# A change to a kernel

A Trainium2 kernel in raw Bass. Each change is traced through the code before it is run; then its result is given, and at the end why.

## The inputs

From the reference program:

~~~python
kernel_name = 'mk_adaln_ffn_d1_seqx_r4_41c87e'
~~~

The reference program's inputs, by name, type and shape:

~~~text
x: float32 [8, 512, 256]
itok_BxS_0_999: int32 [8, 512]
itok_BxS_0_4: int32 [8, 512]
cond_512: float32 [8, 128]
cond_64: float32 [8, 64]
fside_Bx32_0: float32 [8, 32]
mask_BxS_ik0: int32 [8, 512]
L0_cond_pw_g: float32 [250, 256]
L0_cond_pw_b: float32 [250, 256]
L0_cond_cp_g: float32 [5, 256]
L0_cond_cp_b: float32 [5, 256]
L0_cond_tm_g: float32 [5, 256]
L0_cond_tm_b: float32 [5, 256]
L0_cond_ms_g: float32 [3, 256]
L0_cond_ms_b: float32 [3, 256]
L0_cond_mem_W1: float32 [128, 256]
L0_cond_mem_b1: float32 [256]
L0_cond_mem_W2: float32 [256, 256]
L0_cond_mem_b2: float32 [256]
L0_cond_mem_g: float32 [256]
L0_cond_mem_be: float32 [256]
L0_cond_noi_W1: float32 [64, 256]
L0_cond_noi_b1: float32 [256]
L0_cond_noi_W2: float32 [256, 256]
L0_cond_noi_b2: float32 [256]
L0_cond_noi_g: float32 [256]
L0_cond_noi_be: float32 [256]
L0_cond_res_W1: float32 [32, 256]
L0_cond_res_b1: float32 [256]
L0_cond_res_W2: float32 [256, 256]
L0_cond_res_b2: float32 [256]
L0_cond_res_g: float32 [256]
L0_cond_res_be: float32 [256]
L0_cond_int_W1: float32 [1536, 256]
L0_cond_int_b1: float32 [256]
L0_cond_int_W2: float32 [256, 256]
L0_cond_int_b2: float32 [256]
L0_cond_int_g: float32 [256]
L0_cond_int_be: float32 [256]
L0_cond_aw: float32 [6]
L0_ffn_gate_w: float32 [16, 256]
L0_ffn_w1: float32 [16, 128, 256]
L0_ffn_w3: float32 [16, 128, 256]
L0_ffn_w2: float32 [16, 256, 128]
L0_ffn_sw1: float32 [128, 256]
L0_ffn_sw3: float32 [128, 256]
L0_ffn_sw2: float32 [256, 128]
~~~

## The kernel

This version passes the check below. Parts that the changes do not touch are left out, as marked.

~~~python
from contextlib import ExitStack
import numpy as np
import concourse.bass as bass
from concourse import mybir
F32 = mybir.dt.float32
F32R = mybir.dt.float32r
BF16 = mybir.dt.bfloat16
I32 = mybir.dt.int32
ALU = mybir.AluOpType
ACT = mybir.ActivationFunctionType
AX = mybir.AxisListType
P = 128
NB, S, D = 8, 512, 256
T = NB * S
TJ = S // P
KT = D // P
NE, TOPK, HID = 16, 4, 128
EPS = 1e-5
BT = 2
# ... lines 20 to 27 left out
SEL = 64
NC, NM = 5, 3
EW = KT * 2 * HID + D
NLATE = 6
C_ID, C_UP, C_CAP, C_SEL, C_TOK, C_END = 0, 128, 256, 272, 273, 277
def wait_past(eng, sem, value):
    if not isinstance(value, int) or value > 0:
        eng.wait_ge(sem, value)
class Shared:
    pass
def build(nc, x, pw_ids, sel_ids, pw_tab, consts, aw, int_w1, int_w2, int_b1, norm_bc,
# ... lines 39 to 46 left out
    with ExitStack() as whole:
        sems = {}
        def sem(name):
            sems[name] = whole.enter_context(nc.semaphore(name))
            return sems[name]
        def psum(name, shape):
            return whole.enter_context(nc.psum_tensor(name, shape, F32))
        def sb(name, shape, dt=F32):
            return whole.enter_context(nc.sbuf_tensor(name, shape, dt))
# ... lines 56 to 59 left out
        ident = cst[:, C_ID:C_ID + P]
        banks = [psum(f"bank{i}", [P, 512]) for i in range(8)]
        late = wff[:, NE - NLATE:NE, :, :].rearrange("p e h c -> p (e h c)")
        xs = late[:, 0:2 * 8 * S].rearrange("p (h k s) -> p h k s", h=2, k=8)
# ... lines 64 to 69 left out
        g.ident, g.banks, g.xs, g.wff_at = ident, banks, xs, wff_at
# ... lines 71 to 73 left out
def tokens_block(nc, g, sem):
    wff, cst, base, ident, xs = g.wff, g.cst, g.base, g.ident, g.xs
    T0, T1, G0, G1, H0, H1, Y0, Y1 = g.banks
    tb, gb, hb, yb = [T0, T1], [G0, G1], [H0, H1], [Y0, Y1]
    with ExitStack() as ctx:
        def sb(name, shape, dt=F32):
            return ctx.enter_context(nc.sbuf_tensor(name, shape, dt))
        wsh = sb("wsh", [P, 2, EW], F32R)
        wint = sb("wint", [P, 2, 8, D], F32R)
        wout = sb("wout", [P, 2, KT, D], F32R)
        wgate = sb("wgate", [P, 2, KT, NE], F32R)
        tab = sb("tab", [SEL, 4, D], F32R)
        btab = sb("btab", [SEL, D], F32R)
# ... lines 87 to 90 left out
        vbias = sb("vbias", [P, KT, NB])
# ... lines 92 to 94 left out
        xt = sb("xt", [P, TJ, D])
        pid = sb("pid", [P, 2, TJ], I32)
        gt = sb("gt", [P, TJ, 2 * D])
        xh = sb("xh", [P, TJ, D])
        xhT = sb("xhT", [P, KT, S])
        hhT = sb("hhT", [P, KT, S])
        prod = sb("prod", [P, 3, S])
        oh = sb("oh", [SEL, S], F32R)
        ids = sb("ids", [SEL, S], I32)
        st1, st2, st3 = (sb(f"st{i}", [P, TJ, 6]) for i in (1, 2, 3))
# ... lines 105 to 110 stand in the diff
        repl = sb("repl", [P, TJ, 24])
        mask = sb("mask", [P, TJ, NE], BF16)
# ... lines 113 to 125 left out
        sact = sb_at("sact", [P, KT, S])
        ssp = sb_at("ssp", [P, 2, KT, S], F32R)
        pay = [sb_at(f"pay{i}", [P, TJ, ROW]) for i in (0, 1)]
        csp = sb_at("csp", [P, 2, KT, S], F32R)
        ysh = sb_at("ysh", [P, TJ, D])
# ... lines 131 to 151 left out
        s_x, s_ids, s_gt = sem("x_in"), sem("ids_in"), sem("gathered")
        s_pid = [sem("pid_in0"), sem("pid_in1")]
# ... lines 154 to 159 stand in the diff
        s_xh, s_u1, s_u2, s_hh = sem("xhat"), sem("gained"), sem("shifted"), sem("hhat")
        s_xT, s_xhT, s_hhT, s_g = sem("x_turned"), sem("xhat_turned"), sem("hhat_turned"), sem("gains")
        s_xhi, s_xlo, s_xhc, s_hhc = sem("x_hi"), sem("x_lo"), sem("xhat_copied"), sem("hhat_copied")
        s_oh, s_prod, s_phi, s_plo = sem("onehot"), sem("product"), sem("product_hi"), sem("product_lo")
        s_hid, s_silu, s_shi, s_slo = sem("hidden"), sem("hidden_silu"), sem("silu_hi"), sem("silu_lo")
        s_y2, s_c, s_cn, s_cT = sem("second"), sem("centred"), sem("c_rows"), sem("c_turned")
        s_chi, s_clo, s_gate = sem("c_hi"), sem("c_lo"), sem("logits")
        s_top, s_exp, s_rank, s_idx, s_pay = sem("top_step"), sem("exp_done"), sem("ranks"), sem("slots"), sem("row_ready")
        s_sc = [sem("rows_out0"), sem("rows_out1")]
        s_h, s_ss, s_sa, s_ahi, s_alo = sem("shared_h"), sem("shared_silu"), sem("shared_act"), sem("shared_hi"), sem("shared_lo")
        s_ys, s_ysh, s_acc, s_st = sem("shared_y"), sem("shared_out"), sem("sums_begun"), sem("shared_stored")
        s_k, s_pk, s_ak, s_ek = sem("dve_setup"), sem("pool_setup"), sem("act_setup"), sem("pe_setup")
        s_go = sem("wait_held")
        def held(eng):
            eng.sem_inc(s_go, 1)
        def held_wait(eng, sem, value):
            if not isinstance(value, int) or value > 0:
# ... lines 177 to 182 left out
        def _(sp):
# ... lines 184 to 198 left out
            def store_shared(n):
                held_wait(sp, s_ysh, KT * (n + 1))
                sp.dma_start(g.acc_b[0][:, bass.ds(n, 1), :, :].rearrange("p o j d -> p (o j) d"), ysh[:]).then_inc(s_st, 16)
# ... lines 202 to 226 left out
                    sp.dma_start(g.accs[a][T + t * P:T + (t + 1) * P, :], zeros[:]).then_inc(s_acc, 16)
            def back(n, par):
# ... lines 229 to 252 stand in the diff
            pool.memset(ones_bf[:], 1.0).then_inc(s_pk, 1)
            def rstd(rs, ve, s_ve, s_rs, n):
                pool.wait_ge(s_ve, n + 1)
                pool.tensor_tensor(rs[:], ve[:], neghalf[:, 0:TJ], ALU.pow).then_inc(s_rs, 1)
            def gathers(n, par):
                pool.wait_ge(s_pid[par], 8 * (n - par) + 16)
                wait_past(pool, s_hhT, KT * n)
                held(pool)
                for j in range(TJ):
                    pool.indirect_dma_start(gt[:, j, :], None, g.pw_tab,
                                            bass.IndirectOffsetOnAxis(ap=pid[:, par, j:j + 1], axis=0)).then_inc(s_gt, 16)
            def shift(n):
                pool.wait_ge(s_u1, n + 1)
                pool.tensor_tensor(gt[:, :, 0:D], gt[:, :, 0:D], gt[:, :, D:2 * D], ALU.add).then_inc(s_u2, 1)
            def scatter(n, par, first, last):
                if first == 0:
                    pool.wait_ge(s_pay, n + 1)
                    pool.wait_ge(s_idx, n + 1)
                    held(pool)
                for q in range(first, last):
                    j, k = q // TOPK, q % TOPK
                    pool.indirect_dma_start(g.xlist, bass.IndirectOffsetOnAxis(ap=idx[par][:, j, k:k + 1], axis=0),
                                            pay[par][:, j, :], None).then_inc(s_sc[par], 16)
            gathers(0, 0)
            pool.wait_ge(s_pk, 2)
            rstd(rs1, ve1, s_ve1, s_rs1, 0)
            shift(0)
            rstd(rs2, ve2, s_ve2, s_rs2, 0)
# ... lines 281 to 311 stand in the diff
        def _(act):
            def x_hi(n, h):
                if n is not None:
# ... lines 315 to 320 stand in the diff
                act.activation(xhT[:, h, :], tb[h][:], ACT.Copy).then_inc(s_xhc, 1)
            def hh_copy(n, h):
                act.wait_ge(s_hhT, KT * n + h + 1)
                act.activation(hhT[:, h, :], tb[h][:], ACT.Copy).then_inc(s_hhc, 1)
            def p_hi(n, q):
                act.wait_ge(s_prod, 6 * n + q + 1)
                act.activation(xs[:, 0, kslot(q), :], prod[:, q % 3, :], ACT.Copy).then_inc(s_phi, 1)
            def silu(n, h):
                act.wait_ge(s_hid, KT * n + h + 1)
                wait_past(act, s_alo, n)
                wait_past(act, s_ys, KT * n)
                held(act)
                act.activation(sact[:, h, :], hb[h][:], ACT.Silu, bias=vbias[:, h, bass.ds(n, 1)]).then_inc(s_silu, 1)
                act.wait_ge(s_silu, KT * n + h + 1)
                act.activation(ssp[:, 0, h, :], sact[:, h, :], ACT.Copy).then_inc(s_shi, 1)
            def c_hi(n, h):
                act.wait_ge(s_cT, KT * n + h + 1)
                wait_past(act, s_h, 2 * n)
                act.activation(csp[:, 0, h, :], tb[h][:], ACT.Copy).then_inc(s_chi, 1)
            def exps(n):
                act.wait_ge(s_top, TOPS * n + 5)
                act.activation(ex[:], ex[:], ACT.Exp).then_inc(s_exp, 1)
# ... lines 343 to 349 stand in the diff
                act.activation(ssp[:, 0, 0, :], sact[:, 1, :], ACT.Copy).then_inc(s_ahi, 1)
            def shared_out(n):
# ... lines 352 to 359 stand in the diff
            def split_hi_n(n, par):
                s = (par + SETUP_EXPERTS + 1) % 2
                act.wait_ge(s_stage[s], 8 * (n + SETUP_EXPERTS + 1 - s) + 16)
                held(act)
                act.activation(wff[:, bass.ds(n + SETUP_EXPERTS, 1), 0, :].rearrange("p o c -> p (o c)"),
# ... lines 365 to 370 stand in the diff
                for h in range(KT):
                    ins = act.activation(m_h[:, i, h, :], H0[:, (i * KT + h) * 32:(i * KT + h) * 32 + 32], ACT.Silu,
                                         bias=m_cols[:, 0, h, i:i + 1])
# ... lines 374 to 383 stand in the diff
            ins.then_inc(s_ak, 1)
            for q in range(4):
                p_hi(0, q)
            for h in (0, 1):
                hh_copy(0, h)
            act.wait_ge(s_ek, 3)
            act.wait_ge(s_k, K_TAB)
            act.activation(tabhi[:, 0, :], Y0[0:SEL, 0:D], ACT.Copy).then_inc(s_ak, 1)
            act.wait_ge(s_c5, 48)
            act.activation(wgate[:, 0, :, :], rawg[:], ACT.Copy)
            act.activation(wout[:, 0, :, :], rawo[:], ACT.Copy).then_inc(s_ak, 1)
            for q in range(4, 6):
# ... lines 396 to 432 stand in the diff
        def _(pe):
            def three(out, l, r, start=True, stop=True):
                pe.matmul(out, l(0), r(0), start=start, stop=False)
                pe.matmul(out, l(0), r(1), start=False, stop=False)
                return pe.matmul(out, l(1), r(0), start=False, stop=stop)
            def turn(h, src):
                for j in range(TJ):
                    mm = pe.transpose(tb[h][:, j * P:(j + 1) * P], src(j, h), ident)
                return mm
# ... lines 442 to 488 stand in the diff
                    o = yb[j // 2][:, (j % 2) * D:(j % 2 + 1) * D]
                    for k in range(KT):
                        three(o, lambda w: ssp[:, w, k, j * P:(j + 1) * P], lambda w: wout[:, w, k, :],
                              start=(k == 0), stop=False)
                    pe.matmul(o, ones[:], tab[:, 3, :], start=False, stop=True).then_inc(s_y2, 1)
            def logits(n):
                pe.wait_ge(s_chi, KT * (n + 1))
                pe.wait_ge(s_clo, KT * (n + 1))
                for j in range(TJ):
                    for k in range(KT):
# ... lines 499 to 509 stand in the diff
                pe.wait_ge(s_top, TOPS * n + 6)
                pe.matmul(Y1[:, 0:TJ * NE], upper[:], mask[:].rearrange("p j e -> p (j e)"), start=True, stop=False,
                          skip_group_check=True)
                for d in range(1, TJ):
                    pe.matmul(Y1[:, d * NE:TJ * NE], ones_bf[:], mask[:, 0:TJ - d, :].rearrange("p j e -> p (j e)"),
                              start=False, stop=(d == TJ - 1), skip_group_check=True)
                for j in range(TJ):
                    mm = pe.matmul(Y1[:, TJ * NE:(TJ + 1) * NE], ones_bf[:], mask[:, j, :], start=(j == 0),
                                   stop=(j == TJ - 1), skip_group_check=True)
                mm.then_inc(s_rank, 1)
# ... lines 520 to 529 stand in the diff
            for i in range(3):
                for h in range(KT):
                    mm = pe.matmul(H0[:, (i * KT + h) * 32:(i * KT + h) * 32 + 32], m_w1[:, i, h * P:(h + 1) * P],
                                   m_in[:, i, :], start=True, stop=True)
            mm.then_inc(s_ek, 1)
            pe.wait_ge(s_ak, 2)
            for i in range(3):
                for k in range(KT):
                    mm = pe.matmul(H1[32 * i:32 * i + 32, 0:D], m_h[:, i, k, :], m_w2[:, i, k, :],
# ... lines 539 to 546 stand in the diff
                for k in range(KT):
                    mm = pe.matmul(Y0[0:SEL, 0:D], rawtb[:, t, k, :], raw[:, w, k, :], start=(q + k == 0),
                                   stop=(q == 2 and k == KT - 1))
            mm.then_inc(s_ek, 1)
            pe.wait_ge(s_k, K_TAB)
            for q in range(4):
                gains(0, q)
            pe.wait_ge(s_k, K_MLN)
            for k in range(KT):
                mm = pe.transpose(Y1[:, k * 96:(k + 1) * 96], m_b2[0:96, k * P:(k + 1) * P], ident[0:96, 0:96])
# ... lines 557 to 561 left out
            for h in range(KT):
                for i in range(3):
                    for k in range(KT):
                        mm = pe.matmul(H0[:, h * NB:(h + 1) * NB], raw[:, 2 + i, k, h * P:(h + 1) * P], m_t[:, i, k, :],
                                       start=(i + k == 0), stop=(i == 2 and k == KT - 1))
            mm.then_inc(s_ek, 1)
            pe.wait_ge(s_k, K_END)
# ... lines 569 to 599 stand in the diff
                for j in range(TJ):
                    v.bn_stats(st[:, j, :], src(j)).then_inc(s_bn, 1)
                for j in range(TJ):
                    if j == 0:
                        v.wait_ge(s_bn, TJ * (n + 1))
                        held(v)
                    v.bn_aggr(mv[:, j, :], st[:, j, :]).then_inc(s_mv, 1)
                v.wait_ge(s_mv, TJ * (n + 1))
                v.tensor_scalar(ve[:], mv[:, :, 1:2].rearrange("p j o -> p (j o)"), EPS, None, ALU.add).then_inc(s_ve, 1)
# ... lines 609 to 620 stand in the diff
                v.tensor_tensor(gt[:, :, 0:D], gt[:, :, 0:D], xh[:], ALU.mult).then_inc(s_u1, 1)
# ... lines 622 to 632 stand in the diff
                v.tensor_scalar(oh[:], ids[:], cst[0:SEL, C_SEL:C_SEL + 1], None, ALU.is_equal).then_inc(s_oh, 1)
            def x_lo(n, h):
                v.wait_ge(s_xhi, KT * n + h + 1)
                v.tensor_tensor(xs[:, 1, h, :], tb[h][:], xs[:, 0, h, :].bitcast(F32), ALU.subtract).then_inc(s_xlo, 1)
            def product(n, q):
                h = q % 2
                v.wait_ge(s_g, 6 * n + q + 1)
                v.wait_ge(s_xhc if q < 4 else s_hhc, KT * n + h + 1)
                wait_past(v, s_plo, 6 * n + q - 2)
                v.tensor_tensor(prod[:, q % 3, :], gb[q % 2][:], (xhT if q < 4 else hhT)[:, h, :], ALU.mult).then_inc(s_prod, 1)
            def p_lo(n, q):
                v.wait_ge(s_phi, 6 * n + q + 1)
                v.tensor_tensor(xs[:, 1, kslot(q), :], prod[:, q % 3, :], xs[:, 0, kslot(q), :].bitcast(F32),
                                ALU.subtract).then_inc(s_plo, 1)
# ... lines 647 to 649 left out
            def c_stats(n):
                v.wait_ge(s_y2, TJ * (n + 1))
                stats(n, lambda j: yb[j // 2][:, (j % 2) * D:(j % 2 + 1) * D], st3, mv3, ve3, s_bn3, s_mv3, s_ve3)
            def c_rows(n, par):
                for j in range(TJ):
                    v.scalar_tensor_tensor(pay[par][:, j, 0:D], yb[j // 2][:, (j % 2) * D:(j % 2 + 1) * D],
                                           mv3[:, j, 0:1], nbc[:, 0, :], ALU.subtract, ALU.mult).then_inc(s_c, 1)
                v.wait_ge(s_rs3, n + 1)
                v.wait_ge(s_c, TJ * (n + 1))
                for j in range(TJ):
                    v.scalar_tensor_tensor(pay[par][:, j, 0:D], pay[par][:, j, 0:D], rs3[:, j:j + 1], nbc[:, 1, :],
                                           ALU.mult, ALU.add).then_inc(s_cn, 1)
            def c_lo(n, h):
                v.wait_ge(s_chi, KT * n + h + 1)
                v.tensor_tensor(csp[:, 1, h, :], tb[h][:], csp[:, 0, h, :].bitcast(F32), ALU.subtract).then_inc(s_clo, 1)
            def top_first(n):
                v.wait_ge(s_gate, n + 1)
                v.tensor_copy(lg[:, :, 0:NE], Y0[:, 0:TJ * NE].rearrange("p (j e) -> p j e", j=TJ)).then_inc(s_top, 1)
                v.wait_ge(s_top, TOPS * n + 1)
                held(v)
                for j in range(TJ):
                    ins = v.max(top8[:, j, :], lg[:, j, 0:NE])
                ins.then_inc(s_top, 1)
                v.wait_ge(s_top, TOPS * n + 2)
                v.tensor_copy(rep8[:, :, 0:TOPK], top8[:, :, 0:TOPK]).then_inc(s_top, 1)
                v.wait_ge(s_top, TOPS * n + 3)
                held(v)
                for j in range(TJ):
                    ins = v.match_replace(repl[:, j, :], rep8[:, j, :], lg[:, j, :], -BIG)
                ins.then_inc(s_top, 1)
                v.tensor_tensor(ex[:], lg[:, :, 0:NE], top8[:, :, 0:1].broadcast_to((P, TJ, NE)), ALU.subtract).then_inc(s_top, 1)
                v.wait_ge(s_top, TOPS * n + 4)
                v.tensor_scalar(mask[:], repl[:, :, 0:NE], -BIG, None, ALU.is_equal).then_inc(s_top, 1)
            def top_second(n, par):
# ... lines 684 to 696 left out
                v.wait_ge(s_top, TOPS * n + 12)
                held(v)
                v.tensor_tensor(pay[par][:, :, COL_W:COL_W + NE], ex[:],
                                exs[:].rearrange("p (j o) -> p j o", o=1).broadcast_to((P, TJ, NE)), ALU.mult).then_inc(s_pay, 1)
                for j in range(TJ):
                    ins = v.max(slot8[:, j, :], slot[:, j, :])
                ins.then_inc(s_top, 1)
                v.tensor_tensor(base[:], base[:], Y1[:, TJ * NE:(TJ + 1) * NE], ALU.add).then_inc(s_top, 1)
                v.wait_ge(s_top, TOPS * n + 14)
                v.tensor_scalar(idx[par][:], slot8[:, :, 0:TOPK], -1.0, None, ALU.add).then_inc(s_idx, 1)
# ... lines 707 to 713 stand in the diff
            def split_lo(c, w, e, s):
                v.wait_ge(s_split_hi, c + 1)
                v.tensor_tensor(w[:, e, 1, :] if e is not None else w[:, 1, :], stage[:, s, :],
                                (w[:, e, 0, :] if e is not None else w[:, 0, :]).bitcast(F32), ALU.subtract).then_inc(s_split_lo, 1)
            def split_lo_n(n, par):
                s = (par + SETUP_EXPERTS + 1) % 2
                e = bass.ds(n + SETUP_EXPERTS, 1)
                v.wait_ge(s_split_hi, n + SETUP_EXPERTS + 2)
                v.tensor_tensor(wff[:, e, 1, :].rearrange("p o c -> p (o c)"), stage[:, s, :],
                                wff[:, e, 0, :].rearrange("p o c -> p (o c)").bitcast(F32), ALU.subtract).then_inc(s_split_lo, 1)
# ... lines 724 to 738 left out
            k(v.tensor_scalar(w6, awt, tmp[:, 2:3], None, ALU.subtract))
            assert count[0] == K_AWD, count
            k(v.tensor_copy(upper[:], cst[:, C_UP:C_UP + P]))
# ... lines 742 to 748 stand in the diff
            seen()
            k(v.tensor_scalar(w6, w6, tmp[:, 4:5], None, ALU.mult))
            seen()
            v.wait_ge(s_c2, 16)
            for i in range(6):
                ins = v.tensor_scalar(raw[:, i, :, :], raw[:, i, :, :], w6[:, i:i + 1], None, ALU.mult)
# ... lines 755 to 779 left out
            for q in range(2):
                p_lo(0, q)
            h_stats(0)
            v.wait_ge(s_pk, 3)
            k(v.tensor_scalar(m_b2[:], m_b2[:], tmp[0:96, 14:15], tmp[0:96, 1:2], ALU.subtract, ALU.mult))
            assert count[0] == K_MLN, count
            for q in range(2, 4):
# ... lines 787 to 793 stand in the diff
                    ins = v.tensor_scalar(m_t[:, i, kt, :], Y1[:, kt * 96 + 32 * i:kt * 96 + 32 * i + NB],
                                          m_cols[:, 1, kt, i:i + 1], m_cols[:, 2, kt, i:i + 1], ALU.mult, ALU.add)
# ... lines 796 to 798 left out
            for q, src in enumerate((wm[:], raw[:, 0, :, :], raw[:, 1, :, :], raw[:, 5, :, :])):
                ins = v.tensor_tensor(wint[:, 1, KT * q:KT * q + KT, :], src, wint[:, 0, KT * q:KT * q + KT, :].bitcast(F32),
# ... lines 801 to 826 left out
            k(ins)
            assert count[0] == K_END, count
# ... lines 829 to 882 stand in the diff
TOPS = 14
# ... lines 884 to 889 left out
def experts_block(nc, g, sem):
    wff, cst, base, ident = g.wff, g.cst, g.base, g.ident
    X, H, A, Y = g.banks[0:2], g.banks[2:4], g.banks[4:6], g.banks[6:8]
    with ExitStack() as ctx:
        def sb(name, shape, dt=F32):
            return ctx.enter_context(nc.sbuf_tensor(name, shape, dt))
# ... lines 896 to 914 left out
        s_xT, s_xhi, s_xlo = sem("rows_turned"), sem("rows_hi"), sem("rows_lo")
# ... lines 916 to 921 left out
        def held(eng):
            eng.sem_inc(s_go, 1)
# ... lines 924 to 970 left out
        def _(act):
            def step(s, q, on):
# ... lines 973 to 991 left out
        def _(pe):
            pe.wait_ge(s_route, R_ROUTE)
            for q in range(2):
                mm = pe.matmul(A[0][0:1, q * P:(q + 1) * P], route[:, q:q + 1], ident, start=True, stop=True)
            mm.then_inc(s_cols, 1)
            pe.wait_ge(s_table, 1)
            def step(s, q, on):
                if on[0]:
                    n = 2 * RING
                    pe.wait_ge(s_in[q], 16 * (s // n) + 16 if isinstance(s, int) else (16 // n) * (s - q) + 16)
                    for k in range(KT):
                        for t in range(BT):
                            mm = pe.transpose(X[q % 2][:, (k * BT + t) * P:(k * BT + t + 1) * P],
                                              rows[q][:, t, k * P:(k + 1) * P], ident)
                    mm.then_inc(s_xT, 1)
                if on[1]:
# ... lines 1008 to 1010 left out
                    for t in range(BT):
                        for k in range(KT):
                            at = (k * BT + t) * P
                            for x, w in ((0, 0), (0, 1), (1, 0)):
                                mm = pe.matmul(H[i][:, t * 2 * HID:(t + 1) * 2 * HID], xT[i][:, x, at:at + P],
# ... lines 1016 to 1209 left out
~~~

## The check

Each version is built for the chip and then run in the instruction-level simulator with its race detector on. The run must end, and the outputs must be finite and agree with the reference within bounds. A version can fail by a data race, a semaphore race, a deadlock, NaN or inf, wrong values, a read of memory that it has not written, or a refusal by the build. The simulator fills memory that was never written with NaN and refuses most reads of bytes that still belong to an earlier tile.

## Change 1, to the kernel above

~~~diff
--- before.py
+++ after.py
@@ -105,6 +105,7 @@
         mv1, mv2, mv3 = (sb(f"mv{i}", [P, TJ, 2]) for i in (1, 2, 3))
         ve1, ve2, ve3 = (sb(f"ve{i}", [P, TJ]) for i in (1, 2, 3))
         rs1, rs2, rs3 = (sb(f"rs{i}", [P, TJ]) for i in (1, 2, 3))
+        nm1, nm2 = (sb(f"nm{i}", [P, TJ]) for i in (1, 2))
         lg = sb("lg", [P, TJ, 24])
         top8 = sb("top8", [P, TJ, 8])
         rep8 = sb("rep8", [P, TJ, 8])
@@ -154,6 +155,7 @@
         s_c1, s_c2, s_c3, s_c4, s_c5 = (sem(f"setup_in{i}") for i in range(5))
         s_stage = [sem("stage_in0"), sem("stage_in1")]
         s_split_hi, s_split_lo = sem("expert_hi"), sem("expert_lo")
+        s_nm1, s_nm2 = sem("shift1"), sem("shift2")
         s_bn1, s_mv1, s_ve1, s_rs1 = sem("bn1"), sem("mv1"), sem("ve1"), sem("rstd1")
         s_bn2, s_mv2, s_ve2, s_rs2 = sem("bn2"), sem("mv2"), sem("ve2"), sem("rstd2")
         s_bn3, s_mv3, s_ve3, s_rs3 = sem("bn3"), sem("mv3"), sem("ve3"), sem("rstd3")
@@ -229,24 +231,26 @@
                 start_sums(n)
                 c = n + SETUP_EXPERTS + 1
                 load_chunk(c, c - 1, (par + SETUP_EXPERTS + 1) % 2)
-            def step(n, par, front):
+            def step(n, par, front, prev):
                 back(n, par)
+                if prev:
+                    store_shared(n - 1)
                 if front:
                     load_front(n + 2)
                     load_pid(n + 2, par)
-                store_shared(n)
-            step(0, 0, True)
+            step(0, 0, True, False)
             with sp.Fori(0, NB // 2 - 2) as m:
                 for q in (1, 2):
-                    step(2 * m + q, q % 2, True)
-            step(NB - 3, 1, True)
-            step(NB - 2, 0, False)
+                    step(2 * m + q, q % 2, True, True)
+            step(NB - 3, 1, True, True)
+            step(NB - 2, 0, False, True)
             start_sums(NB - 1)
+            store_shared(NB - 2)
             for e in range(NE - NLATE, NE):
                 load_chunk(e + 1, e, (e + 1) % 2)
             store_shared(NB - 1)
             sp.wait_ge(s_acc, 16 * (NACC * BT + NB))
-            sp.wait_ge(s_st, 16 * NB)
+            sp.wait_ge(s_st, 16 * (NB + 1))
         @block.gpsimd
         def _(pool):
             pool.memset(neghalf[:], -0.5).then_inc(s_pk, 1)
@@ -281,31 +285,29 @@
             pool.wait_ge(s_k, K_MVE)
             pool.tensor_tensor(tmp[0:96, 1:2], tmp[0:96, 0:1], neghalf[0:96, 0:1], ALU.pow).then_inc(s_pk, 1)
             gathers(1, 1)
-            def step(n, par, front, prev):
+            def step(n, par, front, prev, ahead):
                 if front:
                     rstd(rs1, ve1, s_ve1, s_rs1, n + 1)
+                    shift(n + 1)
                 if prev:
-                    scatter(n - 1, 1 - par, 0, 6)
-                if front:
-                    shift(n + 1)
+                    scatter(n - 1, 1 - par, 0, 3)
+                if front:
                     rstd(rs2, ve2, s_ve2, s_rs2, n + 1)
                 if prev:
-                    scatter(n - 1, 1 - par, 6, 11)
+                    scatter(n - 1, 1 - par, 3, 12)
                 rstd(rs3, ve3, s_ve3, s_rs3, n)
                 if prev:
-                    scatter(n - 1, 1 - par, 11, 16)
-            step(0, 0, True, False)
-            gathers(2, 0)
+                    scatter(n - 1, 1 - par, 12, 16)
+                if ahead:
+                    gathers(n + 2, par)
+            step(0, 0, True, False, True)
             with pool.Fori(0, NB // 2 - 2) as m:
                 for q in (1, 2):
-                    n = 2 * m + q
-                    step(n, q % 2, True, True)
-                    gathers(n + 2, q % 2)
-            step(5, 1, True, True)
-            gathers(7, 1)
-            step(6, 0, True, True)
-            step(7, 1, False, True)
-            scatter(7, 1, 0, 16)
+                    step(2 * m + q, q % 2, True, True, True)
+            step(NB - 3, 1, True, True, True)
+            step(NB - 2, 0, True, True, False)
+            step(NB - 1, 1, False, True, False)
+            scatter(NB - 1, 1, 0, 16)
             for p in (0, 1):
                 pool.wait_ge(s_sc[p], 16 * TOPK * TJ * (NB // 2))
         @block.scalar
@@ -315,6 +317,19 @@
                     act.wait_ge(s_xT, KT * n + h + 1)
                     wait_past(act, s_hid, KT * n)
                     act.activation(xs[:, 0, h, :], tb[h][:], ACT.Copy).then_inc(s_xhi, 1)
+            def x_norm(n):
+                act.wait_ge(s_nm1, n + 1)
+                wait_past(act, s_xhT, KT * n)
+                held(act)
+                for j in range(TJ):
+                    act.activation(xh[:, j, :], xt[:, j, :], ACT.Identity, bias=nm1[:, j:j + 1],
+                                   scale=rs1[:, j:j + 1]).then_inc(s_xh, 1)
+            def h_norm(n):
+                act.wait_ge(s_nm2, n + 1)
+                held(act)
+                for j in range(TJ):
+                    act.activation(gt[:, j, 0:D], gt[:, j, 0:D], ACT.Identity, bias=nm2[:, j:j + 1],
+                                   scale=rs2[:, j:j + 1]).then_inc(s_hh, 1)
             def xh_copy(n, h):
                 act.wait_ge(s_xhT, KT * n + h + 1)
                 wait_past(act, s_prod, 6 * n)
@@ -343,7 +358,7 @@
             def shared_silu(n):
                 act.wait_ge(s_h, 2 * n + 1)
                 act.wait_ge(s_slo, KT * n + KT)
-                act.activation(sact[:, 0, :], hb[0][:], ACT.Silu).then_inc(s_ss, 1)
+                act.activation(sact[:, 0, :], gb[0][:], ACT.Silu).then_inc(s_ss, 1)
             def shared_hi(n):
                 act.wait_ge(s_sa, n + 1)
                 act.wait_ge(s_y2, TJ * n + TJ)
@@ -352,8 +367,8 @@
                 for b in (0, 1):
                     act.wait_ge(s_ys, 2 * n + b + 1)
                     if b == 0:
-                        wait_past(act, s_st, 16 * n)
-                    act.activation(ysh[:, 2 * b:2 * b + 2, :].rearrange("p j d -> p (j d)"), yb[b][:], ACT.Copy).then_inc(s_ysh, 1)
+                        act.wait_ge(s_st, 16 * (n + 1))
+                    act.activation(ysh[:, 2 * b:2 * b + 2, :].rearrange("p j d -> p (j d)"), gb[b][:], ACT.Copy).then_inc(s_ysh, 1)
             def split_hi(c, dst, s):
                 act.wait_ge(s_stage[s], 16 * (c // 2 + 1))
                 act.activation(dst, stage[:, s, :], ACT.Copy).then_inc(s_split_hi, 1)
@@ -365,6 +380,7 @@
                                stage[:, s, :], ACT.Copy).then_inc(s_split_hi, 1)
             act.wait_ge(s_k, K_AWD)
             act.activation(w6, w6, ACT.Exp).then_inc(s_ak, 1)
+            x_norm(0)
             act.wait_ge(s_ek, 1)
             act.wait_ge(s_c3, 80)
             for i in range(3):
@@ -374,10 +390,12 @@
             ins.then_inc(s_ak, 1)
             act.wait_ge(s_c1, 48)
             act.activation(tabhi[:], rawtab[:], ACT.Copy).then_inc(s_ak, 1)
+            act.sem_inc(s_st, 16)
+            for h in (0, 1):
+                xh_copy(0, h)
             for h in (0, 1):
                 x_hi(0, h)
-            for h in (0, 1):
-                xh_copy(0, h)
+            h_norm(0)
             act.wait_ge(s_k, K_WM)
             for k, src in enumerate((wm[:], raw[:, 0, :, :], raw[:, 1, :, :], raw[:, 5, :, :])):
                 ins = act.activation(wint[:, 0, KT * k:KT * k + KT, :], src, ACT.Copy)
@@ -396,37 +414,43 @@
                 p_hi(0, q)
             for c in range(SETUP_EXPERTS + 1):
                 split_hi(c, wsh[:, 0, :] if c == 0 else wff[:, c - 1, 0, :], c % 2)
-            def step(n, par, front):
-                for h in (0, 1):
-                    silu(n, h)
+            def step(n, front, prev):
+                if prev:
+                    shared_silu(n - 1)
+                    exps(n - 1)
+                    shared_hi(n - 1)
+                if front:
+                    x_norm(n + 1)
+                if prev:
+                    shared_out(n - 1)
+                silu(n, 0)
+                if front:
+                    for h in (0, 1):
+                        xh_copy(n + 1, h)
+                    h_norm(n + 1)
+                silu(n, 1)
                 if front:
                     for h in (0, 1):
                         x_hi(n + 1, h)
-                    for h in (0, 1):
-                        xh_copy(n + 1, h)
-                    for q in (0, 1):
+                    for q in (0, 1, 2, 3):
                         p_hi(n + 1, q)
-                for h in (0, 1):
-                    c_hi(n, h)
-                if front:
-                    for q in (2, 3):
-                        p_hi(n + 1, q)
-                exps(n)
-                shared_silu(n)
-                if front:
                     for h in (0, 1):
                         hh_copy(n + 1, h)
                     for q in (4, 5):
                         p_hi(n + 1, q)
-                shared_hi(n)
-                shared_out(n)
-            step(0, 0, True)
+                for h in (0, 1):
+                    c_hi(n, h)
+            step(0, True, False)
             split_hi_n(0, 0)
             with act.Fori(0, NB // 2 - 1) as m:
                 for q in (1, 2):
-                    step(2 * m + q, q % 2, True)
+                    step(2 * m + q, True, True)
                     split_hi_n(2 * m + q, q % 2)
-            step(NB - 1, 1, False)
+            step(NB - 1, False, True)
+            shared_silu(NB - 1)
+            exps(NB - 1)
+            shared_hi(NB - 1)
+            shared_out(NB - 1)
             for e in range(NE - NLATE, NE):
                 split_hi(e + 1, wff[:, e, 0, :], (e + 1) % 2)
         @block.tensor
@@ -442,47 +466,43 @@
             def turn_x(n):
                 pe.wait_ge(s_x, 16 * (n + 1))
                 for h in (0, 1):
-                    wait_past(pe, s_hhc, KT * (n - 1) + h + 1)
+                    pe.wait_ge(s_xhc, KT * n + h + 1)
                     turn(h, lambda j, h: xt[:, j, h * P:(h + 1) * P]).then_inc(s_xT, 1)
             def turn_xh(n):
                 pe.wait_ge(s_xh, TJ * (n + 1))
                 for h in (0, 1):
-                    pe.wait_ge(s_xhi, KT * n + h + 1)
-                    pe.wait_ge(s_xlo, KT * n + h + 1)
+                    wait_past(pe, s_hhc, KT * (n - 1) + h + 1)
                     turn(h, lambda j, h: xh[:, j, h * P:(h + 1) * P]).then_inc(s_xhT, 1)
             def turn_c(n, par, front):
                 pe.wait_ge(s_cn, TJ * (n + 1))
                 for h in (0, 1):
-                    if front:
-                        pe.wait_ge(s_xhc, KT * (n + 1) + h + 1)
-                    else:
-                        pe.wait_ge(s_hhc, KT * n + h + 1)
+                    pe.wait_ge(s_hhc, KT * (n + 1 if front else n) + h + 1)
                     turn(h, lambda j, h: pay[par][:, j, h * P:(h + 1) * P]).then_inc(s_cT, 1)
             def turn_hh(n):
                 pe.wait_ge(s_hh, TJ * (n + 1))
                 for h in (0, 1):
-                    pe.wait_ge(s_xhc, KT * n + h + 1)
-                    wait_past(pe, s_chi, KT * (n - 1) + h + 1)
-                    wait_past(pe, s_clo, KT * (n - 1) + h + 1)
+                    pe.wait_ge(s_xhi, KT * n + h + 1)
+                    pe.wait_ge(s_xlo, KT * n + h + 1)
                     turn(h, lambda j, h: gt[:, j, h * P:(h + 1) * P]).then_inc(s_hhT, 1)
             def gains(n, q):
                 table, h = (1, 1, 2, 2, 0, 0)[q], q % 2
                 pe.wait_ge(s_oh, n + 1)
-                wait_past(pe, s_prod, 6 * n + q - 1)
+                if q < 2:
+                    wait_past(pe, s_ysh, KT * (n - 1))
+                else:
+                    pe.wait_ge(s_prod, 6 * n + q - 1)
                 pe.matmul(gb[q % 2][:], tab[:, table, h * P:(h + 1) * P], oh[:], start=True, stop=True).then_inc(s_g, 1)
-            def hidden(n):
-                pe.wait_ge(s_phi, 6 * (n + 1))
-                pe.wait_ge(s_plo, 6 * (n + 1))
+            def hidden(n, h):
                 pe.wait_ge(s_xlo, KT * (n + 1))
-                pe.wait_ge(s_xhi, KT * (n + 1))
-                for h in (0, 1):
-                    wait_past(pe, s_ss if h == 0 else s_sa, n)
-                    for k in range(8):
-                        three(hb[h][:], lambda w: wint[:, w, k, h * P:(h + 1) * P], lambda w: xs[:, w, k, :],
-                              start=(k == 0), stop=False)
-                    pe.matmul(hb[h][:], btab[:, h * P:(h + 1) * P], oh[:], start=False, stop=True).then_inc(s_hid, 1)
+                pe.wait_ge(s_plo, 6 * n + 4)
+                for k in (0, 1, 4, 5, 6, 7, 2, 3):
+                    if h == 0 and k == 2:
+                        pe.wait_ge(s_plo, 6 * (n + 1))
+                    three(hb[h][:], lambda w: wint[:, w, k, h * P:(h + 1) * P], lambda w: xs[:, w, k, :],
+                          start=(k == 0), stop=False)
+                pe.matmul(hb[h][:], btab[:, h * P:(h + 1) * P], oh[:], start=False, stop=True).then_inc(s_hid, 1)
             def second(n):
-                wait_past(pe, s_ysh, 2 * n)
+                wait_past(pe, s_idx, n)
                 pe.wait_ge(s_shi, KT * (n + 1))
                 pe.wait_ge(s_slo, KT * (n + 1))
                 for j in range(TJ):
@@ -499,11 +519,11 @@
                         mm = three(Y0[:, j * NE:(j + 1) * NE], lambda w: csp[:, w, k, j * P:(j + 1) * P],
                                    lambda w: wgate[:, w, k, :], start=(k == 0), stop=(k == KT - 1))
                 mm.then_inc(s_gate, 1)
-            def shared_first(n):
-                pe.wait_ge(s_silu, KT * (n + 1))
+            def shared_first(n, after):
+                pe.wait_ge(s_prod, 6 * (after + 1))
                 for i in (0, 1):
                     for k in range(KT):
-                        mm = three(hb[i][:], lambda w: wsh[:, w, k * 2 * HID + i * HID:k * 2 * HID + (i + 1) * HID],
+                        mm = three(gb[i][:], lambda w: wsh[:, w, k * 2 * HID + i * HID:k * 2 * HID + (i + 1) * HID],
                                    lambda w: csp[:, w, k, :], start=(k == 0), stop=(k == KT - 1))
                     mm.then_inc(s_h, 1)
             def ranks(n):
@@ -520,10 +540,9 @@
             def shared_second(n):
                 pe.wait_ge(s_ahi, n + 1)
                 pe.wait_ge(s_alo, n + 1)
-                pe.wait_ge(s_idx, n + 1)
                 for b in (0, 1):
                     for j in (2 * b, 2 * b + 1):
-                        mm = three(yb[b][:, (j % 2) * D:(j % 2 + 1) * D], lambda w: ssp[:, w, 0, j * P:(j + 1) * P],
+                        mm = three(gb[b][:, (j % 2) * D:(j % 2 + 1) * D], lambda w: ssp[:, w, 0, j * P:(j + 1) * P],
                                    lambda w: wsh[:, w, KT * 2 * HID:EW])
                     mm.then_inc(s_ys, 1)
             pe.wait_ge(s_c3, 80)
@@ -539,8 +558,8 @@
                                    start=(k == 0), stop=(k == KT - 1))
             mm.then_inc(s_ek, 1)
             pe.wait_ge(s_c1, 48)
+            turn_xh(0)
             turn_x(0)
-            turn_xh(0)
             pe.wait_ge(s_c4, 32)
             pe.wait_ge(s_k, K_WM)
             for q, (t, w) in enumerate(((0, 0), (1, 1), (2, 5))):
@@ -569,31 +588,38 @@
             pe.wait_ge(s_ak, 6)
             pe.wait_ge(s_split_hi, 1)
             pe.wait_ge(s_split_lo, 1)
-            def step(n, par, front):
-                hidden(n)
+            def step(n, par, front, prev):
+                if prev:
+                    logits(n - 1)
+                    shared_first(n - 1, n)
+                hidden(n, 0)
+                if prev:
+                    ranks(n - 1)
+                    shared_second(n - 1)
+                if front:
+                    turn_xh(n + 1)
+                hidden(n, 1)
                 if front:
                     turn_x(n + 1)
-                    turn_xh(n + 1)
-                    gains(n + 1, 0)
-                    gains(n + 1, 1)
+                    for q in (0, 1):
+                        gains(n + 1, q)
                 second(n)
                 if front:
-                    gains(n + 1, 2)
-                    gains(n + 1, 3)
+                    for q in (2, 3):
+                        gains(n + 1, q)
+                    turn_hh(n + 1)
+                    for q in (4, 5):
+                        gains(n + 1, q)
                 turn_c(n, par, front)
-                logits(n)
-                shared_first(n)
-                if front:
-                    turn_hh(n + 1)
-                    gains(n + 1, 4)
-                    gains(n + 1, 5)
-                ranks(n)
-                shared_second(n)
-            step(0, 0, True)
+            step(0, 0, True, False)
             with pe.Fori(0, NB // 2 - 1) as m:
                 for q in (1, 2):
-                    step(2 * m + q, q % 2, True)
-            step(NB - 1, 1, False)
+                    step(2 * m + q, q % 2, True, True)
+            step(NB - 1, 1, False, True)
+            logits(NB - 1)
+            shared_first(NB - 1, NB - 1)
+            ranks(NB - 1)
+            shared_second(NB - 1)
         @block.vector
         def _(v):
             def stats(n, src, st, mv, ve, s_bn, s_mv, s_ve):
@@ -609,12 +635,10 @@
             def x_stats(n):
                 v.wait_ge(s_x, 16 * (n + 1))
                 stats(n, lambda j: xt[:, j, :], st1, mv1, ve1, s_bn1, s_mv1, s_ve1)
-            def x_norm(n):
+            def x_shift(n):
                 v.wait_ge(s_rs1, n + 1)
-                wait_past(v, s_xhT, KT * n)
-                for j in range(TJ):
-                    v.tensor_scalar(xh[:, j, :], xt[:, j, :], mv1[:, j, 0:1], rs1[:, j:j + 1], ALU.subtract,
-                                    ALU.mult).then_inc(s_xh, 1)
+                v.scalar_tensor_tensor(nm1[:], mv1[:, :, 0:1].rearrange("p j o -> p (j o)"), -1.0, rs1[:], ALU.mult,
+                                       ALU.mult).then_inc(s_nm1, 1)
             def gain(n):
                 v.wait_ge(s_gt, 16 * TJ * (n + 1))
                 v.wait_ge(s_xh, TJ * (n + 1))
@@ -622,11 +646,10 @@
             def h_stats(n):
                 v.wait_ge(s_u2, n + 1)
                 stats(n, lambda j: gt[:, j, 0:D], st2, mv2, ve2, s_bn2, s_mv2, s_ve2)
-            def h_norm(n):
+            def h_shift(n):
                 v.wait_ge(s_rs2, n + 1)
-                for j in range(TJ):
-                    v.tensor_scalar(gt[:, j, 0:D], gt[:, j, 0:D], mv2[:, j, 0:1], rs2[:, j:j + 1], ALU.subtract,
-                                    ALU.mult).then_inc(s_hh, 1)
+                v.scalar_tensor_tensor(nm2[:], mv2[:, :, 0:1].rearrange("p j o -> p (j o)"), -1.0, rs2[:], ALU.mult,
+                                       ALU.mult).then_inc(s_nm2, 1)
             def onehot(n):
                 v.wait_ge(s_ids, 16 * (n + 1))
                 wait_past(v, s_hid, KT * n)
@@ -707,7 +730,7 @@
             def shared_act(n):
                 v.wait_ge(s_ss, n + 1)
                 v.wait_ge(s_h, 2 * n + 2)
-                v.tensor_tensor(sact[:, 1, :], sact[:, 0, :], hb[1][:], ALU.mult).then_inc(s_sa, 1)
+                v.tensor_tensor(sact[:, 1, :], sact[:, 0, :], gb[1][:], ALU.mult).then_inc(s_sa, 1)
             def shared_lo(n):
                 v.wait_ge(s_ahi, n + 1)
                 v.tensor_tensor(ssp[:, 1, 0, :], sact[:, 1, :], ssp[:, 0, 0, :].bitcast(F32), ALU.subtract).then_inc(s_alo, 1)
@@ -742,7 +765,7 @@
             k(v.tensor_scalar(ones[:], cst[0:SEL, C_UP:C_UP + P], 0.0, 1.0, ALU.mult, ALU.add))
             v.wait_ge(s_ak, 1)
             k(v.tensor_reduce(tmp[:, 3:4], w6, AX.X, ALU.add))
-            x_norm(0)
+            x_shift(0)
             gain(0)
             seen()
             k(v.reciprocal(tmp[:, 4:5], tmp[:, 3:4]))
@@ -787,7 +810,7 @@
                 product(0, q)
             for q in range(2, 4):
                 p_lo(0, q)
-            h_norm(0)
+            h_shift(0)
             v.wait_ge(s_ek, 4)
             for i in range(3):
                 for kt in range(KT):
@@ -829,54 +852,64 @@
             seen()
             for c in range(SETUP_EXPERTS + 1):
                 split_lo(c, wsh if c == 0 else wff, None if c == 0 else c - 1, c % 2)
-            def step(n, par, front):
+            def step(n, par, front, prev):
+                if prev:
+                    top_first(n - 1)
                 if front:
                     x_stats(n + 1)
-                    x_norm(n + 1)
+                if prev:
+                    shared_act(n - 1)
+                if front:
+                    x_shift(n + 1)
+                if prev:
+                    shared_lo(n - 1)
+                if front:
                     gain(n + 1)
+                if prev:
+                    top_second(n - 1, 1 - par)
+                if front:
+                    h_stats(n + 1)
                 silu_lo(n, 0)
                 if front:
+                    h_shift(n + 1)
                     onehot(n + 1)
                 silu_lo(n, 1)
                 if front:
                     for h in (0, 1):
                         x_lo(n + 1, h)
-                    h_stats(n + 1)
                     for q in (0, 1):
                         product(n + 1, q)
-                    h_norm(n + 1)
-                c_stats(n)
-                if front:
                     for q in (0, 1):
                         p_lo(n + 1, q)
-                c_rows(n, par)
+                c_stats(n)
                 if front:
                     for q in (2, 3):
                         product(n + 1, q)
+                c_rows(n, par)
+                if front:
+                    for q in (2, 3):
+                        p_lo(n + 1, q)
+                    for q in (4, 5):
+                        product(n + 1, q)
+                if front:
+                    p_lo(n + 1, 4)
                 for h in (0, 1):
                     c_lo(n, h)
                 if front:
-                    for q in (2, 3):
-                        p_lo(n + 1, q)
-                top_first(n)
-                if front:
-                    for q in (4, 5):
-                        product(n + 1, q)
-                shared_act(n)
-                if front:
-                    for q in (4, 5):
-                        p_lo(n + 1, q)
-                shared_lo(n)
-                top_second(n, par)
-                if front and not (isinstance(n, int) and n == 0):
+                    p_lo(n + 1, 5)
+                if front and prev:
                     v.wait_ge(s_sc[1 - par], 8 * TOPK * TJ * (n - 1 - (1 - par)) + 16 * TOPK * TJ)
-            step(0, 0, True)
+            step(0, 0, True, False)
             split_lo_n(0, 0)
             with v.Fori(0, NB // 2 - 1) as m:
                 for q in (1, 2):
-                    step(2 * m + q, q % 2, True)
+                    step(2 * m + q, q % 2, True, True)
                     split_lo_n(2 * m + q, q % 2)
-            step(NB - 1, 1, False)
+            step(NB - 1, 1, False, True)
+            top_first(NB - 1)
+            shared_act(NB - 1)
+            shared_lo(NB - 1)
+            top_second(NB - 1, 1)
             for e in range(NE - NLATE, NE):
                 split_lo(e + 1, wff, e, (e + 1) % 2)
 K_AWD, K_WM, K_TAB, K_MVE, K_MLN, K_MT, K_END = 4, 12, 13, 17, 18, 19, 26
~~~

### Trace

1. Hunks in order.
- `nm1`, `nm2`: two `[P, TJ]` fp32 tensors.
- `s_nm1`, `s_nm2`: two new semaphores.
- SP: `store_shared(n - 1)` moves before `load_front(n + 2)`; the final `s_st` wait is 16 higher.
- Pool: `shift` and the scatter pieces are reordered, and `gathers` goes inside `step`.
- ACT: new `x_norm`, `h_norm` writing `xh` and `gt`; `shared_silu` and `shared_out` read `gb`; `s_st` is pre-incremented; setup and step orders change.
- PE: T-bank order becomes xh, x, hh, c; `hidden` is split per h with a new k order; the shared expert uses G0/G1.
- DVE: `x_norm`/`h_norm` become `x_shift`/`h_shift`; `shared_act` reads `gb[1]`; the step order changes.

2. New operands. `nm1` is 16 bytes a partition. `x_shift` computes `mv1 * -1.0 * rs1`, all SBUF tensors over 128 partitions, so they start in one quadrant. ACT then forms `rs1*x + nm1`, which equals `(x - mean)*rstd`. The Trainium skill's ScalarE page gives `func(scale * in + bias)` with per-partition operands allowed, so the form is legal.

3. Reuse of `nm1`, `rs1`, `xh`. Could `x_shift(n+1)` overwrite `nm1` under ACT's `x_norm(n)`? DVE's `gain(n)` waits `s_xh, TJ * (n + 1)` first. Pool's `rs1` write waits `s_ve1`, which follows that `gain`. ACT's `xh` write for n+1 waits `s_nm1` at n+2; DVE reached that only after `h_stats(n)` saw `s_u2`, hence after `gain(n)` had read `xh`. PE's read is covered by `wait_past(act, s_xhT, KT * n)`.

4. T banks. PE's order in step n is `turn_xh(n+1)`, `turn_x(n+1)`, `turn_hh(n+1)`, `turn_c(n)`. Per bank, `turn_xh(n+1)` waits only `s_hhc`; what covers `c_hi`/`c_lo` of n-1? `logits(n-1)` on PE earlier waits `s_chi` and `s_clo` at `KT * n`. For n=0 no `turn_c` came before. The other turns wait `s_xhc`, then `s_xhi`/`s_xlo`, then `s_hhc`.

5. G banks. `shared_first(0, 1)` waits `s_prod` 12, so all products of block 1 are read. `shared_second` waits `s_ahi`/`s_alo`, which follow both shared reads. `gains(n+1, 0)` waits `s_ysh` at 2n, so `shared_out(n-1)` has emptied G0/G1. In step 0 the wait is skipped, but `hidden(0, 0)` has already waited `s_plo` 6.

6. `hidden`. Tables (1,1,2,2,0,0) and the setup pairing (0,0),(1,1),(2,5) put q 4,5 with the second weight group, k slots 2,3. These are taken last, after `s_plo` 6(n+1). k=0 comes first with `start`, and the `btab` matmul stops the group. The dropped `s_ss`/`s_sa` waits are covered for `hb` by `second(n-1)` waiting `s_shi`.

7. Y banks and `s_st`. `second(n)` waits `s_idx` n, after every Y0/Y1 read of n-1. `shared_out(n)` waits 16(n+1), met by the pre-increment plus stores 0..n-1; the final 16·9 = 144 equals 16 + 8·16. The skill's DMA page says a DMA semaphore must be 0 at first DMA use, and here it is 16 before the first store. Is that enforced? No printed line shows it, so this stays a secondary risk.

8. Setup order, x side. ACT issues `act.activation(w6, w6, ACT.Exp).then_inc(s_ak, 1)`, then `x_norm(0)`, which waits `s_nm1` 1. DVE waits `s_ak` 1, then `x_shift(0)` after Pool's `rstd(rs1, ...)`. `gain(0)` then waits `s_xh` 4, which ACT supplies. No cycle here.

9. Setup order, h side. ACT's sequence is: `xh_copy(0, h)`, `x_hi(0, h)`, `h_norm(0)`, `act.wait_ge(s_k, K_WM)`, the `wint` copies, `ins.then_inc(s_ak, 1)`, then `for q in range(4): p_hi(0, q)`. `h_norm(0)` begins with `act.wait_ge(s_nm2, n + 1)`, value 1.
Who raises `s_nm2`? Only `h_shift`, on DVE. Its sole setup call is `h_shift(0)`, in the place of the old `h_norm(0)`.
DVE's sequence before it is: `for q in range(2): p_lo(0, q)`, `h_stats(0)`, `v.wait_ge(s_pk, 3)`, the `m_b2` op, products, `for q in range(2, 4): p_lo(0, q)`, then `h_shift(0)`.

10. Does `p_lo(0, 0)` need ACT? Its first line is `v.wait_ge(s_phi, 6 * n + q + 1)`, value 1. `s_phi` is raised only by `p_hi`, an `act.activation(...)` with `.then_inc(s_phi, 1)`. ACT's first `p_hi` call stands after `h_norm(0)`.
So ACT sits at `s_nm2` >= 1 with `s_nm2` = 0, while DVE sits at `s_phi` >= 1 with `s_phi` = 0. Each increment lies behind the other's wait in its own in-order stream.

11. Could an omitted line break the cycle? Omitted lines are unchanged, and `h_shift` and `s_nm2` are new names, so no omitted line raises `s_nm2`. An ACT `p_hi` ahead of `h_norm(0)` would have to stand between the printed ACT setup lines, which run contiguously from the `x_hi` loop to the `p_hi` loop. In the old code DVE did this normalisation itself after its `p_lo` calls, so ACT never stopped there.

12. The fault is independent of timing. DVE may stop even earlier: `K_WM` is 12 and some `k(...)` calls are in omitted lines, but no placement of those frees `s_nm2`. PE follows: `turn_hh(0)` waits `s_hh` 4, which never rises, and Pool's `gathers(1, 1)` waits `s_hhT` 2.

13. Steady state, briefly. In step n, DVE's `h_shift(n+1)` precedes the `p_lo(n+1, q)` calls, and ACT's `h_norm(n+1)` precedes `p_hi(n+1, q)`, so the loop is consistent. Only setup keeps the old DVE order.

14. Weighing. The setup cycle between ACT's `h_norm(0)` and DVE's `p_lo(0, 0)` is certain on every schedule and comes before any store or block step. The `s_st` pre-increment is only a possible complaint, and no unordered access was found ahead of the cycle. The forecast is a deadlock during setup.

Verdict before the run: it deadlocks (chance of passing: 3 in 100).

### Result

The version deadlocked.

~~~text
DeadlockException: Deadlock detected!
simulate(): machine quiescent with 17 timeline(s) still parked — deadlock:
  Core 0: DVE waits for ACT, ACT waits for DVE.
  The program has branches, so an instruction said to be still to come may never run.
  Core 0: DVE is stuck at I-2302 
~~~

## Trying a fix

Steps 9 and 10 found this fault: "DVE waits for ACT" is `p_lo(0, 0)` at `s_phi` 1, and "ACT waits for DVE" is `h_norm(0)` at `s_nm2` 1. The cut message does not translate I-2302. `h_norm(0)` must follow the four setup `p_hi` calls.

~~~diff
--- before.py
+++ after.py
@@ -396,5 +396,4 @@
             for h in (0, 1):
                 x_hi(0, h)
-            h_norm(0)
             act.wait_ge(s_k, K_WM)
             for k, src in enumerate((wm[:], raw[:, 0, :, :], raw[:, 1, :, :], raw[:, 5, :, :])):
@@ -403,4 +402,5 @@
             for q in range(4):
                 p_hi(0, q)
+            h_norm(0)
             for h in (0, 1):
                 hh_copy(0, h)
~~~

ACT now raises `s_phi` four times before it waits for `s_nm2`, so DVE can finish `p_lo(0, 3)` and reach `h_shift(0)`. `hh_copy(0, h)` still follows `h_norm(0)`, as `turn_hh(0)` needs. No count or space total changes. The loop and the pre-incremented `s_st` have not yet run, so a hidden fault there, or in left-out setup lines, is the remaining risk. Chance of passing: 82 in 100.

The patched version passed the check.

The pass confirms that moving `h_norm(0)` ends the deadlock and that the loop holds in the simulator; the patched version was not run on a chip. The patch cures the fault and gives up only the earlier place of `h_norm(0)` in ACT's setup. Three corrections: that `p_lo(0, 0)` "is" DVE's stop, here and in step 10, is only likely, as left-out lines could stop it sooner; "must follow" holds only for DVE's present order; and `act.sem_inc(s_st, 16)` had already run, as it stands ahead of `h_norm(0)` on ACT, so only the stores and waits that use `s_st` had not.

## Why change 1 failed

An engine's later increment cannot release its own earlier wait. The rule comes from the code, where each engine runs its own list in order; the Trainium skill's TensorE page gives ACT and DVE strict FIFO queues, so a chip would hang too (not run). Before the change ACT had no such wait in setup: DVE ran `h_norm(0)` itself after its `p_lo` calls.

The trace in hindsight. The forecast was right. Steps 9 and 10 decided it, and step 11 closed the printed ACT stretch.

Step 12 is false in "PE follows: `turn_hh(0)` waits `s_hh` 4": PE stops no later than `pe.wait_ge(s_k, K_MLN)`, 18, whose DVE increment comes after `p_lo(0, 0)`. It also places Pool at `gathers(1, 1)`, but Pool stops earlier, at the latest in `rstd(rs2, ve2, s_ve2, s_rs2, 0)`, which needs `h_stats(0)`.

Step 6's slots for q 4 and 5 rest on the left-out `kslot`.

Step 7's doubt over `act.sem_inc(s_st, 16)` is settled for the check only: the patched version keeps that line and passes. For a chip it stays open, for the reason that step 7 gives.

To carry over. When work moves from one engine to another and gains a new semaphore, trace the setup code apart from the loop: check that the new wait does not stand ahead of increments which the producer of that semaphore needs first.
